# Rework of the DLRM tower's tail: PSUM banks, engine placement and order of work for the last two tiles

A Trainium2 kernel in raw Bass, reviewed for correctness before it was run.

## The reference

~~~python
import numpy as np
import jax
import jax.numpy as jnp
def _softmax(x, axis=-1):
    return jax.nn.softmax(x, axis=axis)
def _gelu(x):
    return jax.nn.gelu(x, approximate=True)
def _silu(x):
    return jax.nn.silu(x)
def _sigmoid(x):
    return jax.nn.sigmoid(x)
def _layernorm(x, axis=-1, eps=1e-05):
    m = jnp.mean(x, axis=axis, keepdims=True)
    v = jnp.var(x, axis=axis, keepdims=True)
    return (x - m) / jnp.sqrt(v + eps)
def _scatter_add(tgt, idx, src, axis=0):
    return tgt.at[idx].add(src)
def _segment_sum(src, seg, n):
    return jax.ops.segment_sum(src, seg, n)
kernel_name = 'mk_dlrm_tower_d1_rec_r8_b9d384'
def setup_inputs(seed: int=0):
    np.random.seed(seed)
    _w = jnp.asarray
    def _rec_inputs():
        import jax
        import jax.numpy as jnp
        _tk = jax.random.key(seed)
        dense_ctx = jax.random.normal(jax.random.fold_in(_tk, 190), (2048, 16), jnp.float32)
        ids = jnp.stack([jax.random.randint(jax.random.fold_in(_tk, 200 + f), (2048,), 0, v, jnp.int32) for f, v in enumerate([1250, 12500, 1000, 1250, 1000, 1000, 1000, 1250, 1000, 1000, 1250, 1250, 12500, 12500, 1000, 12500, 12500, 1250, 1000, 12500, 1250, 12500, 12500, 1250, 1000, 1250, 1000, 1000, 1250, 1000, 1000, 1250])], axis=1)
        tbl_0 = 0.05 * jax.random.normal(jax.random.fold_in(_tk, 500 + 0), (1250, 256), jnp.float32)
        tbl_1 = 0.05 * jax.random.normal(jax.random.fold_in(_tk, 500 + 1), (12500, 256), jnp.float32)
        tbl_2 = 0.05 * jax.random.normal(jax.random.fold_in(_tk, 500 + 2), (1000, 256), jnp.float32)
        tbl_3 = 0.05 * jax.random.normal(jax.random.fold_in(_tk, 500 + 3), (1250, 256), jnp.float32)
        tbl_4 = 0.05 * jax.random.normal(jax.random.fold_in(_tk, 500 + 4), (1000, 256), jnp.float32)
        tbl_5 = 0.05 * jax.random.normal(jax.random.fold_in(_tk, 500 + 5), (1000, 256), jnp.float32)
        tbl_6 = 0.05 * jax.random.normal(jax.random.fold_in(_tk, 500 + 6), (1000, 256), jnp.float32)
        tbl_7 = 0.05 * jax.random.normal(jax.random.fold_in(_tk, 500 + 7), (1250, 256), jnp.float32)
        tbl_8 = 0.05 * jax.random.normal(jax.random.fold_in(_tk, 500 + 8), (1000, 256), jnp.float32)
        tbl_9 = 0.05 * jax.random.normal(jax.random.fold_in(_tk, 500 + 9), (1000, 256), jnp.float32)
        tbl_10 = 0.05 * jax.random.normal(jax.random.fold_in(_tk, 500 + 10), (1250, 256), jnp.float32)
        tbl_11 = 0.05 * jax.random.normal(jax.random.fold_in(_tk, 500 + 11), (1250, 256), jnp.float32)
        tbl_12 = 0.05 * jax.random.normal(jax.random.fold_in(_tk, 500 + 12), (12500, 256), jnp.float32)
        tbl_13 = 0.05 * jax.random.normal(jax.random.fold_in(_tk, 500 + 13), (12500, 256), jnp.float32)
        tbl_14 = 0.05 * jax.random.normal(jax.random.fold_in(_tk, 500 + 14), (1000, 256), jnp.float32)
        tbl_15 = 0.05 * jax.random.normal(jax.random.fold_in(_tk, 500 + 15), (12500, 256), jnp.float32)
        tbl_16 = 0.05 * jax.random.normal(jax.random.fold_in(_tk, 500 + 16), (12500, 256), jnp.float32)
        tbl_17 = 0.05 * jax.random.normal(jax.random.fold_in(_tk, 500 + 17), (1250, 256), jnp.float32)
        tbl_18 = 0.05 * jax.random.normal(jax.random.fold_in(_tk, 500 + 18), (1000, 256), jnp.float32)
        tbl_19 = 0.05 * jax.random.normal(jax.random.fold_in(_tk, 500 + 19), (12500, 256), jnp.float32)
        tbl_20 = 0.05 * jax.random.normal(jax.random.fold_in(_tk, 500 + 20), (1250, 256), jnp.float32)
        tbl_21 = 0.05 * jax.random.normal(jax.random.fold_in(_tk, 500 + 21), (12500, 256), jnp.float32)
        tbl_22 = 0.05 * jax.random.normal(jax.random.fold_in(_tk, 500 + 22), (12500, 256), jnp.float32)
        tbl_23 = 0.05 * jax.random.normal(jax.random.fold_in(_tk, 500 + 23), (1250, 256), jnp.float32)
        tbl_24 = 0.05 * jax.random.normal(jax.random.fold_in(_tk, 500 + 24), (1000, 256), jnp.float32)
        tbl_25 = 0.05 * jax.random.normal(jax.random.fold_in(_tk, 500 + 25), (1250, 256), jnp.float32)
        tbl_26 = 0.05 * jax.random.normal(jax.random.fold_in(_tk, 500 + 26), (1000, 256), jnp.float32)
        tbl_27 = 0.05 * jax.random.normal(jax.random.fold_in(_tk, 500 + 27), (1000, 256), jnp.float32)
        tbl_28 = 0.05 * jax.random.normal(jax.random.fold_in(_tk, 500 + 28), (1250, 256), jnp.float32)
        tbl_29 = 0.05 * jax.random.normal(jax.random.fold_in(_tk, 500 + 29), (1000, 256), jnp.float32)
        tbl_30 = 0.05 * jax.random.normal(jax.random.fold_in(_tk, 500 + 30), (1000, 256), jnp.float32)
        tbl_31 = 0.05 * jax.random.normal(jax.random.fold_in(_tk, 500 + 31), (1250, 256), jnp.float32)
        _rk = jax.random.fold_in(_tk, 7)
        W_top1 = 0.0441942 * jax.random.normal(jax.random.fold_in(_tk, 801), (512, 512), jnp.float32)
        W_top2 = 0.0441942 * jax.random.normal(jax.random.fold_in(_tk, 802), (512, 256), jnp.float32)
        W_top3 = 0.0625 * jax.random.normal(jax.random.fold_in(_tk, 803), (256, 1), jnp.float32)
        b_top1 = jnp.zeros((512,), jnp.float32)
        b_top2 = jnp.zeros((256,), jnp.float32)
        return (dense_ctx, ids, tbl_0, tbl_1, tbl_2, tbl_3, tbl_4, tbl_5, tbl_6, tbl_7, tbl_8, tbl_9, tbl_10, tbl_11, tbl_12, tbl_13, tbl_14, tbl_15, tbl_16, tbl_17, tbl_18, tbl_19, tbl_20, tbl_21, tbl_22, tbl_23, tbl_24, tbl_25, tbl_26, tbl_27, tbl_28, tbl_29, tbl_30, tbl_31, W_top1, b_top1, W_top2, b_top2, W_top3)
    dense_ctx, ids, tbl_0, tbl_1, tbl_2, tbl_3, tbl_4, tbl_5, tbl_6, tbl_7, tbl_8, tbl_9, tbl_10, tbl_11, tbl_12, tbl_13, tbl_14, tbl_15, tbl_16, tbl_17, tbl_18, tbl_19, tbl_20, tbl_21, tbl_22, tbl_23, tbl_24, tbl_25, tbl_26, tbl_27, tbl_28, tbl_29, tbl_30, tbl_31, W_top1, b_top1, W_top2, b_top2, W_top3 = _rec_inputs()
    def _L0_rec_setup():
        import jax, jax.numpy as jnp
        import numpy as np
        B, N, D = (1024, 32, 256)
        key = jax.random.key(seed)
        x = jax.random.normal(key, (B, N, D), dtype=jnp.float32)
        return {'x': x}
    _L0_rec_all = _L0_rec_setup()
    _L0_rec_in = {k: v for k, v in _L0_rec_all.items() if k in ()}
    del _L0_rec_all
    return {'dense_ctx': dense_ctx, 'ids': ids, 'tbl_0': tbl_0, 'tbl_1': tbl_1, 'tbl_2': tbl_2, 'tbl_3': tbl_3, 'tbl_4': tbl_4, 'tbl_5': tbl_5, 'tbl_6': tbl_6, 'tbl_7': tbl_7, 'tbl_8': tbl_8, 'tbl_9': tbl_9, 'tbl_10': tbl_10, 'tbl_11': tbl_11, 'tbl_12': tbl_12, 'tbl_13': tbl_13, 'tbl_14': tbl_14, 'tbl_15': tbl_15, 'tbl_16': tbl_16, 'tbl_17': tbl_17, 'tbl_18': tbl_18, 'tbl_19': tbl_19, 'tbl_20': tbl_20, 'tbl_21': tbl_21, 'tbl_22': tbl_22, 'tbl_23': tbl_23, 'tbl_24': tbl_24, 'tbl_25': tbl_25, 'tbl_26': tbl_26, 'tbl_27': tbl_27, 'tbl_28': tbl_28, 'tbl_29': tbl_29, 'tbl_30': tbl_30, 'tbl_31': tbl_31, 'W_top1': W_top1, 'b_top1': b_top1, 'W_top2': W_top2, 'b_top2': b_top2, 'W_top3': W_top3}
def reference(dense_ctx, ids, tbl_0, tbl_1, tbl_2, tbl_3, tbl_4, tbl_5, tbl_6, tbl_7, tbl_8, tbl_9, tbl_10, tbl_11, tbl_12, tbl_13, tbl_14, tbl_15, tbl_16, tbl_17, tbl_18, tbl_19, tbl_20, tbl_21, tbl_22, tbl_23, tbl_24, tbl_25, tbl_26, tbl_27, tbl_28, tbl_29, tbl_30, tbl_31, W_top1, b_top1, W_top2, b_top2, W_top3):
    import jax
    import jax.numpy as jnp
    def _L0_rec_ref(x):
        import jax, jax.numpy as jnp
        import numpy as np
        B, N, D = (1024, 32, 256)
        b, n, d = x.shape
        iu, ju = jnp.triu_indices(n, k=1)
        dots = jnp.einsum('bnd,bmd->bnm', x, x)
        return dots[:, iu, ju]
    e = jnp.stack([tbl_0[ids[:, 0]], tbl_1[ids[:, 1]], tbl_2[ids[:, 2]], tbl_3[ids[:, 3]], tbl_4[ids[:, 4]], tbl_5[ids[:, 5]], tbl_6[ids[:, 6]], tbl_7[ids[:, 7]], tbl_8[ids[:, 8]], tbl_9[ids[:, 9]], tbl_10[ids[:, 10]], tbl_11[ids[:, 11]], tbl_12[ids[:, 12]], tbl_13[ids[:, 13]], tbl_14[ids[:, 14]], tbl_15[ids[:, 15]], tbl_16[ids[:, 16]], tbl_17[ids[:, 17]], tbl_18[ids[:, 18]], tbl_19[ids[:, 19]], tbl_20[ids[:, 20]], tbl_21[ids[:, 21]], tbl_22[ids[:, 22]], tbl_23[ids[:, 23]], tbl_24[ids[:, 24]], tbl_25[ids[:, 25]], tbl_26[ids[:, 26]], tbl_27[ids[:, 27]], tbl_28[ids[:, 28]], tbl_29[ids[:, 29]], tbl_30[ids[:, 30]], tbl_31[ids[:, 31]]], axis=1)
    z = _L0_rec_ref(e)
    z = z.reshape(z.shape[0], -1)
    h = jnp.concatenate([z, dense_ctx], axis=1)
    h = jnp.maximum(h @ W_top1 + b_top1, 0.0)
    h = jnp.maximum(h @ W_top2 + b_top2, 0.0)
    y = h @ W_top3
    return y
_drawn_inputs = setup_inputs
def setup_inputs(seed=0):
    import zlib
    import numpy as np
    out = dict(_drawn_inputs(seed))
    spreads = {'b_top1': (0.0, 0.1), 'b_top2': (0.0, 0.1)}
    factors = {}
    for name, (base, spread) in spreads.items():
        noise = np.random.default_rng([zlib.crc32(name.encode()), seed]).standard_normal(out[name].shape)
        drawn = base * np.exp(spread * noise) if base else spread * noise
        out[name] = jnp.asarray(drawn.astype(out[name].dtype))
    for name, factor in factors.items():
        out[name] = (out[name] * factor).astype(out[name].dtype)
    return out
~~~

## The kernel before

This version passed the check below.

~~~python
from contextlib import ExitStack
import numpy as np
import concourse.bass as bass
import concourse.mybir as mybir
FIELDS = 32
D = 256
P = 128
BATCH = 2048
CONTEXT = 16
HALF = FIELDS // 2
PAIRS = FIELDS * (FIELDS - 1) // 2
CYCLIC = FIELDS * (HALF - 1)
HIDDEN1 = 512
HIDDEN2 = 256
SMALL_ROWS = 1000
EVEN_FIELDS = [2, 4, 5]
ODD_FIELDS = [6, 8, 9]
SMALL_FIELDS = EVEN_FIELDS + ODD_FIELDS
SMALL = len(SMALL_FIELDS)
SLOTS = SMALL_FIELDS + [f for f in range(FIELDS) if f not in SMALL_FIELDS]
TILES = BATCH // P
def pair_order():
    upper = np.zeros((FIELDS, FIELDS), np.int64)
    rows, cols = np.triu_indices(FIELDS, k=1)
    upper[rows, cols] = upper[cols, rows] = np.arange(PAIRS)
    upper = upper[np.ix_(SLOTS, SLOTS)]
    order = [upper[i, (i + k) % FIELDS] for i in range(FIELDS) for k in range(1, HALF)]
    order += [upper[i, i + HALF] for i in range(HALF)]
    order += list(range(PAIRS, PAIRS + CONTEXT))
    return np.array(order)
def dlrm_tower(nc, dense_ctx, ids, small_ids, tables, w1, b1, w2, b2, w3, out):
    fp32 = mybir.dt.float32
    fp32r = mybir.dt.float32r
    int32 = mybir.dt.int32
    ALU = mybir.AluOpType
    ACT = mybir.ActivationFunctionType
    CHUNKS = D // P
    QUADS = P // FIELDS
    GROUPS = P // QUADS
    FEATURES = PAIRS + CONTEXT
    COLS = FIELDS - 1
    KC = FEATURES // P
    M1 = HIDDEN1 // P
    ZROW = FIELDS + HALF
    SUB = 8
    SP = SMALL_ROWS // SUB
    SP_WIDE = SP // 16 * 16
    EVENS = len(EVEN_FIELDS)
    PAIRED = [list(range(f, min(f + 2, FIELDS))) for f in range(SMALL, FIELDS, 2)]
    ODD_PAIRED = [list(range(f, min(f + 2, SMALL))) for f in range(EVENS, SMALL, 2)]
    UNITS = [(0, unit) for unit in PAIRED + ODD_PAIRED]
    BEGIN = [0, len(UNITS)]
    for later in range(1, TILES):
        UNITS += [(later, unit) for unit in PAIRED]
        BEGIN.append(len(UNITS))
    PLACES = 9
    ACT_UNITS = [0, 2, 4, 6, 8, 10, 12]
    RING = 4
    LOOK_AFTER = [2, 5, 8, 11]
    SPLIT_AFTER = [0, 2, 5, 8]
    EARLY_AFTER = [3, 4, 5, 6]
    FIRST_EARLY_AFTER = [0, 1, 2, 3]
    TURN_FEATURES_AFTER = 6
    PLACE_AFTER = 7
    LATE_LAYER1_AFTER = 11
    LAST_FEATURES_AFTER = 2
    PARTS = 8
    GPP = GROUPS // PARTS
    BANK_GROUPS = GROUPS // 2
    HALVES = 2
    WIDE = 2 * COLS
    LAST_BANKS = 4
    LAST_GROUPS = GROUPS // LAST_BANKS
    AT_ONCE = 2
    STEPS = SUB // AT_ONCE
    IDS_RING = 3
    OUTS = 4 * CHUNKS
    LOOKUPS, FIRST = [], {}
    for step in range(-1, TILES):
        FIRST[step] = len(LOOKUPS)
        n = step + 1
        if step == -1:
            LOOKUPS += [(f, 0, 2) for f in range(EVENS)] + [(EVENS, 1, 2)]
        elif n < TILES and n % 2 == 0:
            LOOKUPS += [(f, n, 2) for f in range(EVENS)]
        elif n < TILES:
            LOOKUPS += [(f, n, min(2, TILES - n)) for f in range(EVENS + (n == 1), SMALL)]
    FIRST[TILES] = len(LOOKUPS)
    PRODUCTS = CHUNKS * SUB * 2
    ctx = ExitStack()
    with ctx:
        def sbuf(name, shape, dt=fp32):
            return ctx.enter_context(nc.sbuf_tensor(name, shape, dt))
        def psum(name, shape):
            return ctx.enter_context(nc.psum_tensor(name, shape, fp32))
        def sem(name):
            return ctx.enter_context(nc.semaphore(name))
        row_ids = sbuf("row_ids", [P, TILES, FIELDS], int32)
        ids_across = sbuf("ids_across", [P, IDS_RING, 2 * P], int32)
        row_numbers = sbuf("row_numbers", [SP, SUB], int32)
        sub_row = sbuf("sub_row", [SP, SUB])
        one_hot = [sbuf(f"one_hot{i}", [SP, SUB, 2 * P], fp32r) for i in range(2)]
        with nc.sbuf_tensor("landed", [SP, SMALL, SUB, 2, D], fp32) as landed:
            pass
        small = sbuf("small", [SP, SMALL, SUB, 2, D], fp32r)
        rows = sbuf("rows", [P, PLACES, 2, D])
        turned = sbuf("turned", [P, CHUNKS, P, FIELDS])
        ahead = sbuf("ahead", [P, SMALL, CHUNKS, 2 * P])
        products = sbuf("products", [P, COLS * (ZROW + 1)])
        area = sbuf("area", [P, SUB * D])
        w1_sb = sbuf("w1_sb", [P, KC, HIDDEN1])
        w2_sb = sbuf("w2_sb", [P, M1, HIDDEN2])
        w3_sb = sbuf("w3_sb", [P, HIDDEN2])
        b1_sb = sbuf("b1_sb", [P, M1])
        b2_sb = sbuf("b2_sb", [P, HIDDEN2])
        ident = sbuf("ident", [P, P])
        y_sb = sbuf("y_sb", [P, TILES])
        quad_ps = psum("quad_ps", [P, LAST_BANKS, 512])
        gram_ps = quad_ps[:, 0:2, :]
        turn_ps = [psum(f"turn_ps{i}", [P, 512]) for i in range(RING - 2)] + [quad_ps[:, b, :] for b in (2, 3)]
        look_ps = psum("look_ps", [P, 512])
        top_ps = psum("top_ps", [P, KC * P])
        features = area[:, 0:FEATURES]
        features_t = area[:, FEATURES:2 * FEATURES].rearrange("p (k s) -> p k s", k=KC)
        hidden1 = area[:, 2 * FEATURES:3 * FEATURES].rearrange("p (m s) -> p m s", m=M1)
        last_h1 = [top_ps, turn_ps[0], turn_ps[2], turn_ps[3]]
        last_h2 = look_ps
        late_h1 = look_ps
        late_h2 = turn_ps[1]
        weighted = area[:, 3 * FEATURES:3 * FEATURES + HIDDEN2]
        y_rows = area[0:TILES, 0:P]
        high_ps = [bank[0:SP, 0:AT_ONCE * D].rearrange("p (r d) -> p r d", r=AT_ONCE)
                   for bank in (gram_ps[:, 1, :], top_ps)]
        square = products[:, 0:COLS * ZROW].rearrange("p (i j) -> p i j", j=ZROW)
        last_features_t = products[:, 0:FEATURES].rearrange("p (k s) -> p k s", k=KC)
        last_hidden1 = products[:, FEATURES:2 * FEATURES].rearrange("p (m s) -> p m s", m=M1)
        diagonal = products[:, :].rearrange("p (i k) -> p i k", k=ZROW + 1)
        row_ids_in = [sem(f"row_ids_in{i}") for i in range(2)]
        ids_across_in = [sem(f"ids_across_in{i}") for i in range(IDS_RING)]
        dense_in = sem("dense_in")
        weights_in = sem("weights_in")
        table_in = [sem(f"table_in{i}") for i in range(SMALL)]
        gathered = [sem(f"gathered{i}") for i in range(PLACES)]
        row_numbers_ready = sem("row_numbers_ready")
        ident_zero = sem("ident_zero")
        ident_ready = sem("ident_ready")
        sub_row_ready = sem("sub_row_ready")
        high_copied = sem("high_copied")
        low_parts = sem("low_parts")
        high_ready = sem("high_ready")
        one_hot_made = sem("one_hot_made")
        looked_up = sem("looked_up")
        look_kept = sem("look_kept")
        act_placed = sem("act_placed")
        dve_placed = sem("dve_placed")
        turn_done = sem("turn_done")
        act_kept = sem("act_kept")
        dve_kept = sem("dve_kept")
        gram_done = sem("gram_done")
        last_gram_done = sem("last_gram_done")
        act_aligned = sem("act_aligned")
        dve_aligned = sem("dve_aligned")
        unfolded = sem("unfolded")
        last_wrapped = sem("last_wrapped")
        dve_picked = sem("dve_picked")
        wrapped = sem("wrapped")
        picked = sem("picked")
        ft_done = sem("ft_done")
        ft_kept = sem("ft_kept")
        h1_done = sem("h1_done")
        last_h1_done = sem("last_h1_done")
        h1_kept = sem("h1_kept")
        late_h1_kept = sem("late_h1_kept")
        h2_done = sem("h2_done")
        h2_kept = sem("h2_kept")
        y_done = sem("y_done")
        y_turned = sem("y_turned")
        y_kept = sem("y_kept")
        y_out = sem("y_out")
        PICKS = 3
        LOADED = KC + 4
        def by_act(n):
            return n - BEGIN[UNITS[n][0]] in ACT_UNITS
        def n_act_kept(n):
            return sum(by_act(m) for m in range(n + 1))
        def n_dve_kept(n):
            return sum(not by_act(m) for m in range(n + 1))
        def n_gathered(n):
            return 16 * sum(len(UNITS[m][1]) for m in range(n % PLACES, n + 1, PLACES))
        def n_ids(n):
            return 16 * (n // IDS_RING + 1)
        block = ctx.enter_context(nc.Block())
        @block.sync
        def _(sp):
            def load_ids(n):
                f, t, tiles = LOOKUPS[n]
                if n >= IDS_RING:
                    sp.wait_ge(one_hot_made, n - IDS_RING + 1)
                sp.dma_start(ids_across[:, n % IDS_RING, 0:tiles * P],
                             small_ids[f, t * P:(t + tiles) * P].partition_broadcast(P),
                             ).then_inc(ids_across_in[n % IDS_RING], 16)
            def load_table(i):
                table = tables[i].rearrange("(p r) d -> p r d", r=SUB)
                sp.dma_start(landed[0:SP_WIDE, i, :, 1, :], table[0:SP_WIDE, :, :]).then_inc(table_in[i], 16)
                sp.dma_start(landed[SP_WIDE:SP, i, :, 1, :], table[SP_WIDE:SP, :, :]).then_inc(table_in[i], 16)
            def load_dense(t):
                if t > 0:
                    sp.wait_ge(ft_done, t)
                sp.dma_start(features[:, PAIRS:FEATURES], dense_ctx[t * P:(t + 1) * P, :]).then_inc(dense_in, 16)
            sp.dma_start(row_ids[:, 0, :], ids[:, 0, :]).then_inc(row_ids_in[0], 16)
            load_ids(0)
            load_table(0)
            load_ids(1)
            load_ids(2)
            load_table(1)
            sp.dma_start(row_ids[:, 1:TILES, :], ids[:, 1:TILES, :]).then_inc(row_ids_in[1], 16)
            load_ids(3)
            load_ids(4)
            for i in range(2, SMALL):
                load_table(i)
            load_dense(0)
            sp.dma_start(w2_sb[:, :, :], w2.rearrange("(k p) n -> p k n", p=P)).then_inc(weights_in, 16)
            sp.dma_start(w3_sb[:, :], w3.rearrange("n a -> (a n)").partition_broadcast(P)).then_inc(weights_in, 16)
            sp.dma_start(b1_sb[:, :], b1).then_inc(weights_in, 16)
            sp.dma_start(b2_sb[:, :], b2.partition_broadcast(P)).then_inc(weights_in, 16)
            for c in range(KC):
                sp.dma_start(w1_sb[:, c, :], w1[c * P:(c + 1) * P, :]).then_inc(weights_in, 16)
            load_ids(5)
            for t in range(TILES):
                if t + 2 in FIRST:
                    for n in range(FIRST[t + 1], FIRST[t + 2]):
                        load_ids(n)
                if t + 1 < TILES:
                    load_dense(t + 1)
            sp.wait_ge(y_kept, 1)
            sp.dma_start(out.rearrange("(t p) a -> t (p a)", p=P), y_rows).then_inc(y_out, 16)
            sp.wait_ge(y_out, 16)
        @block.gpsimd
        def _(pool):
            def gather(n):
                t, unit = UNITS[n]
                if n == 0 or n == BEGIN[1]:
                    pool.wait_ge(row_ids_in[t], 16)
                if n >= PLACES:
                    pool.wait_ge(turn_done, n - PLACES + 1)
                for j, f in enumerate(unit):
                    pool.indirect_dma_start(
                        out=rows[:, n % PLACES, j, :], out_offset=None, in_=tables[f],
                        in_offset=bass.IndirectOffsetOnAxis(ap=row_ids[:, t, f:f + 1], axis=0),
                    ).then_inc(gathered[n % PLACES], 16)
            pool.memset(ident[:, :], 0.0).then_inc(ident_zero, 1)
            pool.wait_ge(ident_zero, 1)
            pool.affine_select(out=ident[:, :], in_=ident[:, :], compare_op=ALU.not_equal, fill=1.0,
                               base=0, pattern=[[-1, P]], channel_multiplier=1).then_inc(ident_ready, 1)
            pool.iota(row_numbers[:, :], pattern=[[1, SUB]], base=0,
                      channel_multiplier=SUB).then_inc(row_numbers_ready, 1)
            for n in range(len(UNITS)):
                gather(n)
        @block.tensor
        def _(pe):
            def turn(n):
                _, unit = UNITS[n]
                pe.wait_ge(gathered[n % PLACES], n_gathered(n))
                if n >= RING:
                    if by_act(n - RING):
                        pe.wait_ge(act_kept, n_act_kept(n - RING))
                    else:
                        pe.wait_ge(dve_kept, n_dve_kept(n - RING))
                for c in range(CHUNKS):
                    for j in range(len(unit)):
                        at = (c * len(unit) + j) * P
                        last = pe.transpose(turn_ps[n % RING][:, at:at + P],
                                            rows[:, n % PLACES, j, c * P:(c + 1) * P], ident[:, :])
                last.then_inc(turn_done, 1)
            def look_up(n, first, end):
                f, _, tiles = LOOKUPS[n]
                width = tiles * P
                if first == 0:
                    pe.wait_ge(one_hot_made, n + 1)
                    if n < SMALL:
                        pe.wait_ge(low_parts, (f + 1) * STEPS)
                    if n > 0:
                        pe.wait_ge(look_kept, n)
                for k in range(first, end):
                    c, r, part = k // (2 * SUB), k // 2 % SUB, k % 2
                    last = pe.matmul(look_ps[:, c * width:(c + 1) * width],
                                     small[:, f, r, part, c * P:(c + 1) * P], one_hot[n % 2][:, r, 0:width],
                                     start=(r == 0 and part == 0), stop=(r == SUB - 1 and part == 1))
                if end == PRODUCTS:
                    last.then_inc(looked_up, 1)
            def gram(t, portion):
                if portion == 0:
                    pe.wait_ge(act_kept, n_act_kept(BEGIN[t + 1] - 1))
                    pe.wait_ge(dve_kept, n_dve_kept(BEGIN[t + 1] - 1))
                    pe.wait_ge(act_placed, t + 1)
                    if t > 0:
                        pe.wait_ge(dve_placed, t)
                    if t > 0:
                        pe.wait_ge(unfolded, t)
                if t == 0 and portion == PARTS // 2:
                    pe.wait_ge(low_parts, SMALL * STEPS)
                for g in range(portion * GPP, (portion + 1) * GPP):
                    at = g % BANK_GROUPS * COLS
                    for c in range(CHUNKS):
                        for q in range(QUADS):
                            s = q * FIELDS + g
                            last = pe.matmul(gram_ps[q * FIELDS:(q + 1) * FIELDS, g // BANK_GROUPS, at:at + COLS],
                                             turned[:, c, s, :], turned[:, c, s, 0:COLS],
                                             start=(c == 0), stop=(c == CHUNKS - 1))
                if portion == PARTS - 1:
                    last.then_inc(gram_done, 1)
            def last_gram(portion):
                t = TILES - 1
                if portion == 0:
                    pe.wait_ge(act_kept, n_act_kept(BEGIN[t + 1] - 1))
                    pe.wait_ge(dve_kept, n_dve_kept(BEGIN[t + 1] - 1))
                    pe.wait_ge(act_placed, t + 1)
                    if t > 0:
                        pe.wait_ge(dve_placed, t)
                    pe.wait_ge(unfolded, t)
                for g in range(portion * GPP, (portion + 1) * GPP):
                    at = g % LAST_GROUPS * WIDE
                    for c in range(CHUNKS):
                        if g // LAST_GROUPS == LAST_BANKS - 1:
                            for q in range(QUADS):
                                s = QUADS * g + q
                                last = pe.matmul(quad_ps[q * FIELDS:(q + 1) * FIELDS, g // LAST_GROUPS, at:at + COLS],
                                                 turned[:, c, s, :], turned[:, c, s, 0:COLS],
                                                 start=(c == 0), stop=(c == CHUNKS - 1))
                            continue
                        for h in range(HALVES):
                            s = QUADS * g + 2 * h
                            pair = turned[:, c, s:s + 2, :]
                            last = pe.matmul(quad_ps[h * 2 * FIELDS:(h + 1) * 2 * FIELDS, g // LAST_GROUPS, at:at + WIDE],
                                             pair.rearrange("d s f -> d (s f)"), pair[:, :, 0:COLS], start=(c == 0), stop=(c == CHUNKS - 1))
                if (portion + 1) * GPP % LAST_GROUPS == 0:
                    last.then_inc(last_gram_done, 1)
            def turn_features(t):
                pe.wait_ge(picked, t * PICKS + 1)
                if t == TILES - 1:
                    pe.wait_ge(dve_picked, 1)
                if t == TILES - 1:
                    pe.wait_ge(y_done, t - 1)
                    pe.wait_ge(ft_kept, t)
                elif t > 0:
                    pe.wait_ge(y_done, t)
                for c in range(KC):
                    if c == KC - 1:
                        if t < TILES - 1:
                            pe.wait_ge(picked, (t + 1) * PICKS)
                        else:
                            pe.wait_ge(picked, t * PICKS + 2)
                            pe.wait_ge(dve_picked, 2)
                        pe.wait_ge(dense_in, (t + 1) * 16)
                    last = pe.transpose(top_ps[:, c * P:(c + 1) * P], features[:, c * P:(c + 1) * P], ident[:, :])
                last.then_inc(ft_done, 1)
            def layer1(t, m):
                if m == 0:
                    pe.wait_ge(ft_kept, t + 1)
                    if t == 0:
                        pe.wait_ge(weights_in, 16 * LOADED)
                    if t == TILES - 2:
                        pe.wait_ge(look_kept, len(LOOKUPS))
                bank = last_h1[m] if t == TILES - 1 else late_h1 if t == TILES - 2 else top_ps
                turned_features = last_features_t if t == TILES - 1 else features_t
                for c in range(KC):
                    last = pe.matmul(bank[:, m * P:(m + 1) * P], w1_sb[:, c, m * P:(m + 1) * P],
                                     turned_features[:, c, :], start=(c == 0), stop=(c == KC - 1))
                if t == TILES - 1:
                    last.then_inc(last_h1_done, 1)
                elif m == M1 - 1:
                    last.then_inc(h1_done, 1)
            def layer2(t):
                bank, hidden = top_ps, hidden1
                if t < TILES - 2:
                    pe.wait_ge(h1_kept, (t + 1) * M1)
                elif t == TILES - 2:
                    pe.wait_ge(late_h1_kept, M1)
                    bank = late_h2
                else:
                    bank, hidden = last_h2, last_hidden1
                for c in range(M1):
                    if t == TILES - 1:
                        pe.wait_ge(h1_kept, (t - 1) * M1 + c + 1)
                    last = pe.matmul(bank[:, 0:HIDDEN2], hidden[:, c, :],
                                     w2_sb[:, c, :], start=(c == 0), stop=(c == M1 - 1))
                last.then_inc(h2_done, 1)
            def turn_all(t):
                for i in range(len(EARLY_AFTER), BEGIN[t + 1] - BEGIN[t]):
                    turn(BEGIN[t] + i)
                    if i == TURN_FEATURES_AFTER:
                        turn_features(t - 1)
                    if t == TILES - 1 and i == LATE_LAYER1_AFTER:
                        layer1(t - 1, 0)
                if t < TILES - 1:
                    for m in range(M1):
                        layer1(t - 1, m)
            def look_between(t, k):
                made = FIRST[t + 1] - FIRST[t]
                for n in range(made):
                    begin, end = (n * (PARTS + 1) + made - 1) // made, ((n + 1) * (PARTS + 1) + made - 1) // made
                    if begin <= k < end:
                        look_up(FIRST[t] + n, PRODUCTS * (k - begin) // (end - begin),
                                PRODUCTS * (k + 1 - begin) // (end - begin))
            pe.wait_ge(ident_ready, 1)
            for i in range(BEGIN[1]):
                turn(i)
                if i in LOOK_AFTER:
                    look_up(LOOK_AFTER.index(i), 0, PRODUCTS)
            for t in range(TILES):
                if t > 0:
                    turn_all(t)
                for k in range(PARTS):
                    look_between(t, k)
                    if t < TILES - 1:
                        gram(t, k)
                    else:
                        last_gram(k)
                    if 0 < t < TILES - 1 and k == 0:
                        layer2(t - 1)
                    early_after = EARLY_AFTER if t > 0 else FIRST_EARLY_AFTER
                    if k in early_after and t + 1 < TILES:
                        turn(BEGIN[t + 1] + early_after.index(k))
                look_between(t, PARTS)
            for m in range(1, M1):
                layer1(TILES - 2, m)
                if m == LAST_FEATURES_AFTER:
                    turn_features(TILES - 1)
            for m in range(M1):
                layer1(TILES - 1, m)
            layer2(TILES - 2)
            layer2(TILES - 1)
            pe.wait_ge(y_done, TILES)
            pe.transpose(top_ps[0:TILES, 0:P], y_sb[:, :], ident[:, :]).then_inc(y_turned, 1)
        @block.scalar
        def _(act):
            def keep_turned(n):
                t, unit = UNITS[n]
                act.wait_ge(turn_done, n + 1)
                if t > 0:
                    act.wait_ge(gram_done, t)
                f = unit[0]
                act.activation(turned[:, :, :, f:f + len(unit)],
                               turn_ps[n % RING][:, 0:CHUNKS * len(unit) * P].rearrange(
                                   "p (c f s) -> p c s f", c=CHUNKS, f=len(unit)), ACT.Copy).then_inc(act_kept, 1)
            def keep_looked_up(n):
                f, _, tiles = LOOKUPS[n]
                act.wait_ge(looked_up, n + 1)
                if n >= FIRST[1]:
                    act.wait_ge(dve_placed, LOOKUPS[n][1] - 1)
                act.activation(ahead[:, f, :, 0:tiles * P],
                               look_ps[:, 0:CHUNKS * tiles * P].rearrange("p (c s) -> p c s", c=CHUNKS),
                               ACT.Copy).then_inc(look_kept, 1)
            def place(t):
                act.wait_ge(look_kept, FIRST[t] if t > 0 else EVENS)
                if t > 0:
                    act.wait_ge(gram_done, t)
                fs, half = (slice(EVENS, SMALL), 1 - t % 2) if t > 0 else (slice(0, EVENS), 0)
                act.activation(turned[:, :, :, fs].rearrange("p c s f -> p f c s"),
                               ahead[:, fs, :, half * P:(half + 1) * P], ACT.Copy).then_inc(act_placed, 1)
            def pick(t):
                act.wait_ge(unfolded, t + 1)
                act.activation(square[:, FIELDS - HALF + 1:COLS, FIELDS:ZROW],
                               square[:, FIELDS - HALF + 1:COLS, 0:HALF], ACT.Copy).then_inc(wrapped, 1)
                act.wait_ge(wrapped, t + 1)
                if t > 0:
                    act.wait_ge(ft_done, t)
                cyclic = features[:, 0:CYCLIC].rearrange("p (i k) -> p i k", i=FIELDS)
                act.activation(cyclic[:, 0:COLS, :], diagonal[:, 0:COLS, 1:HALF], ACT.Copy).then_inc(picked, 1)
                act.activation(cyclic[:, COLS, :], square[:, 0:HALF - 1, COLS], ACT.Copy).then_inc(picked, 1)
                act.activation(features[:, CYCLIC:PAIRS], diagonal[:, 0:HALF, HALF], ACT.Copy).then_inc(picked, 1)
            def align(b):
                act.wait_ge(last_gram_done, b + 1)
                both = quad_ps[:, b, 0:LAST_GROUPS * WIDE].rearrange("p (g h j) -> p h g j", h=2, j=COLS)
                for q in (1, 3):
                    at = slice(q * FIELDS, (q + 1) * FIELDS)
                    act.activation(both[at, 0, :, :], both[at, 1, :, :], ACT.Copy).then_inc(act_aligned, 1)
            def last_pick():
                act.wait_ge(unfolded, TILES)
                act.wait_ge(ft_done, TILES - 1)
                cyclic = features[:, 0:CYCLIC].rearrange("p (i k) -> p i k", i=FIELDS)
                act.activation(cyclic[:, 0:FIELDS - HALF + 1, :], diagonal[:, 0:FIELDS - HALF + 1, 1:HALF],
                               ACT.Copy).then_inc(picked, 1)
                act.activation(features[:, CYCLIC:PAIRS], diagonal[:, 0:HALF, HALF], ACT.Copy).then_inc(picked, 1)
            def keep_features(t):
                act.wait_ge(ft_done, t + 1)
                if 0 < t < TILES - 1:
                    act.wait_ge(h1_done, t)
                act.activation(last_features_t if t == TILES - 1 else features_t, top_ps[:, :].rearrange("p (k s) -> p k s", k=KC),
                               ACT.Copy).then_inc(ft_kept, 1)
            def keep_hidden1(t):
                if t < TILES - 1:
                    act.wait_ge(h1_done, t + 1)
                if t == 0:
                    act.wait_ge(weights_in, 16 * LOADED)
                elif t < TILES - 1:
                    act.wait_ge(h2_done, t)
                hidden = last_hidden1 if t == TILES - 1 else hidden1
                for m in range(M1):
                    if t == TILES - 1:
                        act.wait_ge(last_h1_done, m + 1)
                    bank = last_h1[m] if t == TILES - 1 else top_ps
                    act.activation(hidden[:, m, :], bank[:, m * P:(m + 1) * P], ACT.Relu,
                                   bias=b1_sb[:, m:m + 1]).then_inc(h1_kept, 1)
            def split_high(i):
                act.wait_ge(table_in[i], 32)
                act.activation(small[:, i, :, 0, :], landed[:, i, :, 1, :], ACT.Copy).then_inc(high_ready, 1)
                act.wait_ge(high_ready, i + 1)
                for k in range(STEPS):
                    n = i * STEPS + k
                    if n >= 2:
                        act.wait_ge(low_parts, n - 1)
                    act.activation(high_ps[n % 2], small[:, i, k * AT_ONCE:(k + 1) * AT_ONCE, 0, :],
                                   ACT.Copy).then_inc(high_copied, 1)
            for i in range(BEGIN[1]):
                if i in ACT_UNITS:
                    keep_turned(i)
                if i in SPLIT_AFTER:
                    split_high(SPLIT_AFTER.index(i))
                if i in LOOK_AFTER[:EVENS]:
                    keep_looked_up(LOOK_AFTER.index(i))
                if i == LOOK_AFTER[EVENS]:
                    place(0)
            keep_looked_up(EVENS)
            for i in range(len(SPLIT_AFTER), SMALL):
                split_high(i)
            for t in range(TILES):
                if t > 0:
                    keep_turned(BEGIN[t] + ACT_UNITS[0])
                    keep_turned(BEGIN[t] + ACT_UNITS[1])
                    if FIRST[t] > FIRST[t - 1]:
                        keep_looked_up(FIRST[t] - 1)
                    pick(t - 1)
                    keep_turned(BEGIN[t] + ACT_UNITS[2])
                    keep_turned(BEGIN[t] + ACT_UNITS[3])
                    keep_features(t - 1)
                    keep_turned(BEGIN[t] + ACT_UNITS[4])
                    place(t)
                    keep_turned(BEGIN[t] + ACT_UNITS[5])
                    keep_turned(BEGIN[t] + ACT_UNITS[6])
                    if t < TILES - 1:
                        keep_hidden1(t - 1)
                for n in range(FIRST[t], FIRST[t + 1] - 1):
                    keep_looked_up(n)
            align(0)
            align(2)
            last_pick()
            keep_features(TILES - 1)
            keep_hidden1(TILES - 1)
            act.wait_ge(y_turned, 1)
            act.activation(y_rows, top_ps[0:TILES, 0:P], ACT.Copy).then_inc(y_kept, 1)
        @block.vector
        def _(dve):
            def keep_turned(n):
                t, unit = UNITS[n]
                dve.wait_ge(turn_done, n + 1)
                if t > 0:
                    dve.wait_ge(gram_done, t)
                f = unit[0]
                dve.tensor_copy(turned[:, :, :, f:f + len(unit)],
                                turn_ps[n % RING][:, 0:CHUNKS * len(unit) * P].rearrange(
                                    "p (c f s) -> p c s f", c=CHUNKS, f=len(unit))).then_inc(dve_kept, 1)
            def place_evens(t):
                dve.wait_ge(look_kept, FIRST[t])
                dve.wait_ge(gram_done, t)
                dve.tensor_copy(turned[:, :, :, 0:EVENS].rearrange("p c s f -> p f c s"),
                                ahead[:, 0:EVENS, :, t % 2 * P:(t % 2 + 1) * P]).then_inc(dve_placed, 1)
            def unfold(t):
                dve.wait_ge(gram_done, t + 1)
                if t > 0:
                    dve.wait_ge(picked, t * PICKS)
                grams = gram_ps[:, :, 0:BANK_GROUPS * COLS].rearrange("p b (g j) -> p j b g", j=COLS)
                dve.transpose(square[:, 0:COLS, 0:FIELDS], grams).then_inc(unfolded, 1)
            def align(b):
                dve.wait_ge(last_gram_done, b + 1)
                both = quad_ps[:, b, 0:LAST_GROUPS * WIDE].rearrange("p (g h j) -> p h g j", h=2, j=COLS)
                for q in (1, 3):
                    at = slice(q * FIELDS, (q + 1) * FIELDS)
                    dve.tensor_copy(both[at, 0, :, :], both[at, 1, :, :]).then_inc(dve_aligned, 1)
            def last_unfold():
                dve.wait_ge(picked, (TILES - 1) * PICKS)
                dve.wait_ge(act_aligned, 4)
                dve.wait_ge(dve_aligned, 2)
                dve.wait_ge(last_gram_done, LAST_BANKS)
                grams = quad_ps[:, :, 0:LAST_GROUPS * WIDE].rearrange("p b (g h j) -> p h j b g", h=2, j=COLS)
                dve.transpose(square[:, 0:COLS, 0:FIELDS], grams[:, 0, :, :, :]).then_inc(unfolded, 1)
            def last_pick():
                dve.wait_ge(unfolded, TILES)
                dve.tensor_copy(square[:, FIELDS - HALF + 1:COLS, FIELDS:ZROW],
                                square[:, FIELDS - HALF + 1:COLS, 0:HALF]).then_inc(last_wrapped, 1)
                dve.wait_ge(last_wrapped, 1)
                dve.wait_ge(ft_done, TILES - 1)
                cyclic = features[:, 0:CYCLIC].rearrange("p (i k) -> p i k", i=FIELDS)
                dve.tensor_copy(cyclic[:, FIELDS - HALF + 1:COLS, :],
                                diagonal[:, FIELDS - HALF + 1:COLS, 1:HALF]).then_inc(dve_picked, 1)
                dve.tensor_copy(cyclic[:, COLS, :], square[:, 0:HALF - 1, COLS]).then_inc(dve_picked, 1)
            def keep_late_hidden1():
                dve.wait_ge(h1_done, TILES - 1)
                dve.wait_ge(h2_done, TILES - 2)
                for m in range(M1):
                    dve.tensor_scalar(hidden1[:, m, :], late_h1[:, m * P:(m + 1) * P], b1_sb[:, m:m + 1], 0.0,
                                      ALU.add, ALU.max).then_inc(late_h1_kept, 1)
            def last_layers(t):
                dve.wait_ge(h2_done, t + 1)
                if t == 0:
                    dve.wait_ge(weights_in, 16 * LOADED)
                else:
                    dve.wait_ge(y_done, t)
                bank = last_h2 if t == TILES - 1 else late_h2 if t == TILES - 2 else top_ps
                biased = bank[:, HIDDEN2:2 * HIDDEN2]
                dve.tensor_tensor(biased, bank[:, 0:HIDDEN2], b2_sb[:, :], ALU.add).then_inc(h2_kept, 1)
                dve.wait_ge(h2_kept, t + 1)
                dve.scalar_tensor_tensor(out=weighted, in0=biased, scalar=0.0, in1=w3_sb[:, :],
                                         op0=ALU.max, op1=ALU.mult, accum_out=y_sb[:, t:t + 1]).then_inc(y_done, 1)
            def split_low(i):
                for k in range(STEPS):
                    n, part = i * STEPS + k, slice(k * AT_ONCE, (k + 1) * AT_ONCE)
                    dve.wait_ge(high_copied, n + 1)
                    dve.tensor_tensor(small[:, i, part, 1, :], landed[:, i, part, 1, :], high_ps[n % 2],
                                             ALU.subtract).then_inc(low_parts, 1)
            def make_one_hot(n):
                _, _, tiles = LOOKUPS[n]
                width = tiles * P
                dve.wait_ge(ids_across_in[n % IDS_RING], n_ids(n))
                if n >= 2:
                    dve.wait_ge(looked_up, n - 1)
                for r in range(SUB):
                    last = dve.tensor_scalar(one_hot[n % 2][:, r, 0:width], ids_across[0:SP, n % IDS_RING, 0:width],
                                             sub_row[:, r:r + 1], None, ALU.is_equal)
                last.then_inc(one_hot_made, 1)
            dve.wait_ge(row_numbers_ready, 1)
            dve.tensor_copy(sub_row[:, :], row_numbers[:, :]).then_inc(sub_row_ready, 1)
            dve.wait_ge(sub_row_ready, 1)
            make_one_hot(0)
            make_one_hot(1)
            for i in range(BEGIN[1]):
                if i not in ACT_UNITS:
                    keep_turned(i)
                if i in SPLIT_AFTER:
                    split_low(SPLIT_AFTER.index(i))
                if i in LOOK_AFTER[:2]:
                    make_one_hot(LOOK_AFTER.index(i) + 2)
            make_one_hot(EVENS + 1)
            for i in range(len(SPLIT_AFTER), SMALL):
                split_low(i)
            for t in range(TILES):
                if t > 0:
                    unfold(t - 1)
                    for n in range(BEGIN[t], BEGIN[t + 1]):
                        if not by_act(n):
                            keep_turned(n)
                        if n - BEGIN[t] == PLACE_AFTER:
                            place_evens(t)
                for k, n in enumerate(range(FIRST[t] + 1, FIRST[t + 1] + 1)):
                    if n < len(LOOKUPS):
                        make_one_hot(n)
                    if k == 0 and t > 0:
                        last_layers(t - 1)
            align(1)
            last_unfold()
            last_pick()
            keep_late_hidden1()
            last_layers(TILES - 2)
            last_layers(TILES - 1)
def kernel(**inputs):
    import concourse.bacc as bacc
    from concourse.bass_utils import run_bass_kernel_spmd
    nc = bacc.Bacc("TRN2", target_bir_lowering=False, num_devices=1)
    laid = {name: np.ascontiguousarray(a) for name, a in inputs.items()}
    laid["W_top1"] = np.ascontiguousarray(laid["W_top1"][pair_order()])
    by_slot = laid["ids"][:, SLOTS]
    by_slot[-P:] = by_slot[-P:].reshape(P // FIELDS, FIELDS, -1).transpose(1, 0, 2).reshape(P, -1)
    laid["small_ids"] = np.ascontiguousarray(by_slot[:, :SMALL].T)
    laid["ids"] = np.ascontiguousarray(by_slot.reshape(TILES, P, FIELDS).transpose(1, 0, 2))
    laid["b_top1"] = np.ascontiguousarray(laid["b_top1"].reshape(-1, P).T)
    arrays, aps = {}, {}
    for name, a in laid.items():
        arrays[f"in_{name}"] = a
        aps[name] = nc.dram_tensor(f"in_{name}", a.shape, mybir.dt.from_np(a.dtype), kind="ExternalInput").ap()
    out = nc.dram_tensor("out_y", (BATCH, 1), mybir.dt.float32, kind="ExternalOutput").ap()
    dlrm_tower(nc, aps["dense_ctx"], aps["ids"], aps["small_ids"], [aps[f"tbl_{f}"] for f in SLOTS],
               aps["W_top1"], aps["b_top1"], aps["W_top2"], aps["b_top2"], aps["W_top3"], out)
    r = run_bass_kernel_spmd(nc, [arrays], core_ids=[0])
    return r.results[0]["out_y"]
~~~

## The change

The change shortens the serial end of the kernel. All four banks of the last tile's gram now use the two-sample wide matmul, and the extra alignment of bank 3 is split between ScalarE and VectorE. Layer 1 of tile 14 is spread over three PSUM banks with a completion count per slice, so ScalarE can apply bias and ReLU slice by slice between its other tail work instead of VectorE doing it all at the end. Layer 2 of tile 14 then moves ahead of layer 1 of tile 15.

~~~diff
--- before.py
+++ after.py
@@ -62,9 +62,8 @@
     FIRST_EARLY_AFTER = [0, 1, 2, 3]
     TURN_FEATURES_AFTER = 6
     PLACE_AFTER = 7
     LATE_LAYER1_AFTER = 11
-    LAST_FEATURES_AFTER = 2
     PARTS = 8
     GPP = GROUPS // PARTS
     BANK_GROUPS = GROUPS // 2
     HALVES = 2
@@ -124,9 +123,9 @@
         features_t = area[:, FEATURES:2 * FEATURES].rearrange("p (k s) -> p k s", k=KC)
         hidden1 = area[:, 2 * FEATURES:3 * FEATURES].rearrange("p (m s) -> p m s", m=M1)
         last_h1 = [top_ps, turn_ps[0], turn_ps[2], turn_ps[3]]
         last_h2 = look_ps
-        late_h1 = look_ps
+        late_h1 = [look_ps, turn_ps[0], turn_ps[1], look_ps]
         late_h2 = turn_ps[1]
         weighted = area[:, 3 * FEATURES:3 * FEATURES + HIDDEN2]
         y_rows = area[0:TILES, 0:P]
         high_ps = [bank[0:SP, 0:AT_ONCE * D].rearrange("p (r d) -> p r d", r=AT_ONCE)
@@ -168,8 +167,9 @@
         ft_done = sem("ft_done")
         ft_kept = sem("ft_kept")
         h1_done = sem("h1_done")
         last_h1_done = sem("last_h1_done")
+        late_h1_done = sem("late_h1_done")
         h1_kept = sem("h1_kept")
         late_h1_kept = sem("late_h1_kept")
         h2_done = sem("h2_done")
         h2_kept = sem("h2_kept")
@@ -320,15 +320,8 @@
                     pe.wait_ge(unfolded, t)
                 for g in range(portion * GPP, (portion + 1) * GPP):
                     at = g % LAST_GROUPS * WIDE
                     for c in range(CHUNKS):
-                        if g // LAST_GROUPS == LAST_BANKS - 1:
-                            for q in range(QUADS):
-                                s = QUADS * g + q
-                                last = pe.matmul(quad_ps[q * FIELDS:(q + 1) * FIELDS, g // LAST_GROUPS, at:at + COLS],
-                                                 turned[:, c, s, :], turned[:, c, s, 0:COLS],
-                                                 start=(c == 0), stop=(c == CHUNKS - 1))
-                            continue
                         for h in range(HALVES):
                             s = QUADS * g + 2 * h
                             pair = turned[:, c, s:s + 2, :]
                             last = pe.matmul(quad_ps[h * 2 * FIELDS:(h + 1) * 2 * FIELDS, g // LAST_GROUPS, at:at + WIDE],
@@ -360,15 +353,19 @@
                     if t == 0:
                         pe.wait_ge(weights_in, 16 * LOADED)
                     if t == TILES - 2:
                         pe.wait_ge(look_kept, len(LOOKUPS))
-                bank = last_h1[m] if t == TILES - 1 else late_h1 if t == TILES - 2 else top_ps
+                bank = last_h1[m] if t == TILES - 1 else late_h1[m] if t == TILES - 2 else top_ps
+                if t == TILES - 2 and m == M1 - 1:
+                    pe.wait_ge(late_h1_kept, 1)
                 turned_features = last_features_t if t == TILES - 1 else features_t
                 for c in range(KC):
                     last = pe.matmul(bank[:, m * P:(m + 1) * P], w1_sb[:, c, m * P:(m + 1) * P],
                                      turned_features[:, c, :], start=(c == 0), stop=(c == KC - 1))
                 if t == TILES - 1:
                     last.then_inc(last_h1_done, 1)
+                elif t == TILES - 2:
+                    last.then_inc(late_h1_done, 1)
                 elif m == M1 - 1:
                     last.then_inc(h1_done, 1)
             def layer2(t):
                 bank, hidden = top_ps, hidden1
@@ -423,13 +420,12 @@
                         turn(BEGIN[t + 1] + early_after.index(k))
                 look_between(t, PARTS)
             for m in range(1, M1):
                 layer1(TILES - 2, m)
-                if m == LAST_FEATURES_AFTER:
-                    turn_features(TILES - 1)
+            turn_features(TILES - 1)
+            layer2(TILES - 2)
             for m in range(M1):
                 layer1(TILES - 1, m)
-            layer2(TILES - 2)
             layer2(TILES - 1)
             pe.wait_ge(y_done, TILES)
             pe.transpose(top_ps[0:TILES, 0:P], y_sb[:, :], ident[:, :]).then_inc(y_turned, 1)
         @block.scalar
@@ -468,12 +464,12 @@
                 cyclic = features[:, 0:CYCLIC].rearrange("p (i k) -> p i k", i=FIELDS)
                 act.activation(cyclic[:, 0:COLS, :], diagonal[:, 0:COLS, 1:HALF], ACT.Copy).then_inc(picked, 1)
                 act.activation(cyclic[:, COLS, :], square[:, 0:HALF - 1, COLS], ACT.Copy).then_inc(picked, 1)
                 act.activation(features[:, CYCLIC:PAIRS], diagonal[:, 0:HALF, HALF], ACT.Copy).then_inc(picked, 1)
-            def align(b):
+            def align(b, quarters=(1, 3)):
                 act.wait_ge(last_gram_done, b + 1)
                 both = quad_ps[:, b, 0:LAST_GROUPS * WIDE].rearrange("p (g h j) -> p h g j", h=2, j=COLS)
-                for q in (1, 3):
+                for q in quarters:
                     at = slice(q * FIELDS, (q + 1) * FIELDS)
                     act.activation(both[at, 0, :, :], both[at, 1, :, :], ACT.Copy).then_inc(act_aligned, 1)
             def last_pick():
                 act.wait_ge(unfolded, TILES)
@@ -501,8 +497,13 @@
                         act.wait_ge(last_h1_done, m + 1)
                     bank = last_h1[m] if t == TILES - 1 else top_ps
                     act.activation(hidden[:, m, :], bank[:, m * P:(m + 1) * P], ACT.Relu,
                                    bias=b1_sb[:, m:m + 1]).then_inc(h1_kept, 1)
+            def keep_late_hidden1(m):
+                act.wait_ge(late_h1_done, m + 1)
+                act.wait_ge(h2_done, TILES - 2)
+                act.activation(hidden1[:, m, :], late_h1[m][:, m * P:(m + 1) * P], ACT.Relu,
+                               bias=b1_sb[:, m:m + 1]).then_inc(late_h1_kept, 1)
             def split_high(i):
                 act.wait_ge(table_in[i], 32)
                 act.activation(small[:, i, :, 0, :], landed[:, i, :, 1, :], ACT.Copy).then_inc(high_ready, 1)
                 act.wait_ge(high_ready, i + 1)
@@ -542,10 +543,15 @@
                         keep_hidden1(t - 1)
                 for n in range(FIRST[t], FIRST[t + 1] - 1):
                     keep_looked_up(n)
             align(0)
+            keep_late_hidden1(0)
             align(2)
+            align(3, (3,))
+            keep_late_hidden1(1)
+            keep_late_hidden1(2)
             last_pick()
+            keep_late_hidden1(3)
             keep_features(TILES - 1)
             keep_hidden1(TILES - 1)
             act.wait_ge(y_turned, 1)
             act.activation(y_rows, top_ps[0:TILES, 0:P], ACT.Copy).then_inc(y_kept, 1)
@@ -570,19 +576,18 @@
                 if t > 0:
                     dve.wait_ge(picked, t * PICKS)
                 grams = gram_ps[:, :, 0:BANK_GROUPS * COLS].rearrange("p b (g j) -> p j b g", j=COLS)
                 dve.transpose(square[:, 0:COLS, 0:FIELDS], grams).then_inc(unfolded, 1)
-            def align(b):
+            def align(b, quarters=(1, 3)):
                 dve.wait_ge(last_gram_done, b + 1)
                 both = quad_ps[:, b, 0:LAST_GROUPS * WIDE].rearrange("p (g h j) -> p h g j", h=2, j=COLS)
-                for q in (1, 3):
+                for q in quarters:
                     at = slice(q * FIELDS, (q + 1) * FIELDS)
                     dve.tensor_copy(both[at, 0, :, :], both[at, 1, :, :]).then_inc(dve_aligned, 1)
             def last_unfold():
                 dve.wait_ge(picked, (TILES - 1) * PICKS)
-                dve.wait_ge(act_aligned, 4)
-                dve.wait_ge(dve_aligned, 2)
-                dve.wait_ge(last_gram_done, LAST_BANKS)
+                dve.wait_ge(act_aligned, 5)
+                dve.wait_ge(dve_aligned, 3)
                 grams = quad_ps[:, :, 0:LAST_GROUPS * WIDE].rearrange("p b (g h j) -> p h j b g", h=2, j=COLS)
                 dve.transpose(square[:, 0:COLS, 0:FIELDS], grams[:, 0, :, :, :]).then_inc(unfolded, 1)
             def last_pick():
                 dve.wait_ge(unfolded, TILES)
@@ -593,14 +598,8 @@
                 cyclic = features[:, 0:CYCLIC].rearrange("p (i k) -> p i k", i=FIELDS)
                 dve.tensor_copy(cyclic[:, FIELDS - HALF + 1:COLS, :],
                                 diagonal[:, FIELDS - HALF + 1:COLS, 1:HALF]).then_inc(dve_picked, 1)
                 dve.tensor_copy(cyclic[:, COLS, :], square[:, 0:HALF - 1, COLS]).then_inc(dve_picked, 1)
-            def keep_late_hidden1():
-                dve.wait_ge(h1_done, TILES - 1)
-                dve.wait_ge(h2_done, TILES - 2)
-                for m in range(M1):
-                    dve.tensor_scalar(hidden1[:, m, :], late_h1[:, m * P:(m + 1) * P], b1_sb[:, m:m + 1], 0.0,
-                                      ALU.add, ALU.max).then_inc(late_h1_kept, 1)
             def last_layers(t):
                 dve.wait_ge(h2_done, t + 1)
                 if t == 0:
                     dve.wait_ge(weights_in, 16 * LOADED)
@@ -656,11 +655,11 @@
                         make_one_hot(n)
                     if k == 0 and t > 0:
                         last_layers(t - 1)
             align(1)
+            align(3, (1,))
             last_unfold()
             last_pick()
-            keep_late_hidden1()
             last_layers(TILES - 2)
             last_layers(TILES - 1)
 def kernel(**inputs):
     import concourse.bacc as bacc
~~~

## The check

The check is the build for the chip, then a run in the instruction-level simulator with its race detector on. The run must end, and the outputs must be finite and agree with the reference within bounds. The ways it can end:

A. it passes
B. a data race: two accesses to the same memory (SBUF, PSUM or DRAM) that nothing orders, a PSUM bank conflict among them
C. a semaphore race: a wait that different increments can meet, or an increment or clear that is not ordered with a wait and can change what the wait sees
D. deadlock or hang: instructions wait on each other for ever, whether the build finds the cycle, the simulator stops, or the run times out
E. NaN or inf turns up in an output or on the way
F. wrong values: finite, but they differ from the reference by more than the check allows
G. a read of memory that was never written or still holds another tile's data, or an access out of bounds
H. the build refuses the kernel: no space, an operand or instruction that the hardware rules do not allow, or a check of the builder such as low-precision accumulation
I. the chip stops the program with an error

## The review, before the run

Only the tail is touched: tile 15's gram, tile 14's layers 1 and 2, and the start of tile 15's layers.

**Bank reuse by `late_h1 = [look_ps, turn_ps[0], turn_ps[1], look_ps]`.**
- Tile 15's units are 197 to 209. `turn_ps[0]` last holds 208 and `turn_ps[1]` last holds 209. `last_gram(0)` waits for every `act_kept` and `dve_kept`, and slices 1 and 2 follow it on PE, so both banks are drained.
- Slice 0 waits `look_kept, len(LOOKUPS)`.
- Slice 3 returns to `look_ps` while ScalarE may be reading slice 0 there. `pe.wait_ge(late_h1_kept, 1)` orders the whole bank, not only the columns.
- `layer2(14)` writes `turn_ps[1]`, which held slice 2. `pe.wait_ge(late_h1_kept, M1)` covers that.
- `layer1(15, 1)` writes `turn_ps[0]` over slice 1's columns. It now follows `layer2(14)`, so the same wait protects it.
- `layer2(15)` overwrites `look_ps` after slice 3 was kept, again by that wait.

**Counts.**
- `late_h1_done` gets four increments from PE, and ScalarE waits for 1, 2, 3 and 4.
- `h1_done` now ends at 14. The highest remaining waits are `keep_hidden1(13)` and `keep_features(14)`, both 14.
- `h2_done` reaches 14 in `layer2(13)` during tile 14. `act.wait_ge(h2_done, TILES - 2)` is therefore met, and it protects `hidden1` from being overwritten early.
- `act_aligned` gets 2+2+1 = 5 and `dve_aligned` gets 2+1 = 3, matching `last_unfold`. The dropped `last_gram_done` wait is implied by both `align(3, ...)` calls.
- `h1_kept` is 56 after tile 13, and `layer2(15)` waits for 57 to 60. That is unchanged.

**Cycles.**
- PE stops at slice 3 for ScalarE's `keep_late_hidden1(0)`. That needs only `last_gram_done` 1, `late_h1_done` 1 and `h2_done` 14, all issued earlier on PE.
- `turn_features(15)` needs both last picks. These need `last_unfold`, which needs the eight alignments, which need only the gram.
- `keep_late_hidden1(3)` sits after ScalarE's `last_pick` and needs slice 3, issued before `turn_features(15)`. ScalarE's `last_pick` needs `ft_done` 15, set in `turn_all(15)`.
- `layer2(14)` then needs `late_h1_kept` 4, and `layer1(15, 0)` needs `ft_kept` 16. No wait points back.

**Bank 3 layout.** Eight groups of `WIDE` = 62 take 496 of 512 columns. Odd quarters hold their own gram in columns 31 to 61 of each group. Aligning quarters 1 and 3 moves it to columns 0 to 30, where `grams[:, 0, ...]` reads. Sample index 4g+q is the same as in the replaced narrow path, so the id permutation still fits. Every column read by the copy is written by the wide matmul.

**Accumulation bits.** `start=(c == 0)` for halves 0 and 1 falls in different quadrants, and each group ends before the next begins.

**Other reuse.**
- `turn_features(15)` writes `top_ps` after `y_done` 14 and `ft_kept` 15.
- Banks 2 and 3 are reused by `layer1(15, 2)` and `layer1(15, 3)` after `picked` and `dve_picked`, both later than `last_unfold`.
- `last_layers(14)` uses `turn_ps[1]` while PE writes other banks.
- `b1_sb` is already awaited by ScalarE at tile 0.

**Numerics.** Bias plus ReLU on ScalarE is the same function as VectorE's add and max, and it is already used for the other tiles.

**Least trusted place.** `align(3, (3,))` on ScalarE and `align(3, (1,))` on VectorE both wake on `last_gram_done` 4 and touch PSUM bank 3 together. The bytes are disjoint: partitions 96–127 against 32–63. The Trainium skill's PSUM page says collisions are per bank and 32-partition quadrant, and that different quadrants of one bank ran clean. By that rule the pair is legal. Only a checker that ignores partitions would object, and the old code has no such pair as a precedent.

Chances: A 82%, B 10%, C 1%, D 2%, E 0.5%, F 2%, G 1%, H 1%, I 0.5%.

Forecast: A

## The result

The version passed the check. It also gave the right result on a Trainium2 chip.

## An earlier try

An earlier version of this change failed with a data race:

~~~text
PsumBankConflict: PSUM bank conflict (core 0): PE WRITE(look_ps) and the earlier Activation READ(look_ps) both use PSUM bank 6, partitions 0-31, and nothing orders them: the earlier instruction is Activation instruction #340 and engine PE is only synchronized with Activation instructions through #337. Two engines may not access one 2048-byte PSUM bank within the same 32-partition quadrant at the same time, reads included and whether or not their bytes overlap (here partitions 0-127 on Activation and 0-127 on PE): the bank is one single-ported RAM per partition and the hardware does not arbitrate. On trn2 the NEFF runs to completion and NRT reports TRAINIUM_NC_ERROR_TYPE_PSUM_COLLISION (NRT_EXEC_COMPLETED_WITH_ERR, code 1004), a colliding read can return corrupted data and a colliding Activation or DVE write is mostly dropped; measured for every pairing of a PE write, an Activation read or write and a DVE read or write in one block, clean across quadrants and across banks. Order the two with a semaphore wait, or put them on different banks. (neuron-cc's scheduler fences such pairs, in a pass concourse does not run; Tile serializes the accesses to each PSUM bank.)
[cut]
~~~

From that version to this one:

~~~diff
--- before.py
+++ after.py
@@ -124,7 +124,7 @@
         hidden1 = area[:, 2 * FEATURES:3 * FEATURES].rearrange("p (m s) -> p m s", m=M1)
         last_h1 = [top_ps, turn_ps[0], turn_ps[2], turn_ps[3]]
         last_h2 = look_ps
-        late_h1 = look_ps
+        late_h1 = [look_ps, turn_ps[0], turn_ps[1], look_ps]
         late_h2 = turn_ps[1]
         weighted = area[:, 3 * FEATURES:3 * FEATURES + HIDDEN2]
         y_rows = area[0:TILES, 0:P]
@@ -354,7 +354,9 @@
                         pe.wait_ge(weights_in, 16 * LOADED)
                     if t == TILES - 2:
                         pe.wait_ge(look_kept, len(LOOKUPS))
-                bank = last_h1[m] if t == TILES - 1 else late_h1 if t == TILES - 2 else top_ps
+                bank = last_h1[m] if t == TILES - 1 else late_h1[m] if t == TILES - 2 else top_ps
+                if t == TILES - 2 and m == M1 - 1:
+                    pe.wait_ge(late_h1_kept, 1)
                 turned_features = last_features_t if t == TILES - 1 else features_t
                 for c in range(KC):
                     last = pe.matmul(bank[:, m * P:(m + 1) * P], w1_sb[:, c, m * P:(m + 1) * P],
@@ -499,7 +501,7 @@
             def keep_late_hidden1(m):
                 act.wait_ge(late_h1_done, m + 1)
                 act.wait_ge(h2_done, TILES - 2)
-                act.activation(hidden1[:, m, :], late_h1[:, m * P:(m + 1) * P], ACT.Relu,
+                act.activation(hidden1[:, m, :], late_h1[m][:, m * P:(m + 1) * P], ACT.Relu,
                                bias=b1_sb[:, m:m + 1]).then_inc(late_h1_kept, 1)
             def split_high(i):
                 act.wait_ge(table_in[i], 32)
~~~

## Why

The riskiest place is `look_ps`, where ScalarE reads slice 0 of tile 14's layer 1 and PE later writes slice 3. An earlier try, with all four slices there, shows how it breaks.

**One bank for every slice failed.** In that try `late_h1 = look_ps` served all four slices. ScalarE read each slice after waiting on `late_h1_done`, and nothing held PE back from writing later slices into the same bank meanwhile. The slices use different columns, but the tool reports PE WRITE(look_ps) against Activation READ(look_ps) in bank 6, "whether or not their bytes overlap". It adds that PE is "only synchronized with Activation instructions through #337" while the read is #340.

Counting ScalarE's operations gives the same picture. `last_gram(0)` waits for the last `act_kept`. Two copies of `align(0)` follow, and the next operation is `keep_late_hidden1(0)`. That #340 is this read is an inference from the count.

**What orders it now.** `late_h1 = [look_ps, turn_ps[0], turn_ps[1], look_ps]` puts slices 1 and 2 in banks that no slice-0 reader touches. Slice 3 returns to `look_ps`, and PE first executes `pe.wait_ge(late_h1_kept, 1)`. Only ScalarE increments that semaphore, in order, so 1 means slice 0 was read.

The two borrowed banks are free. Tile 15 has units 197 to 209. The last user of `turn_ps[0]` is 208 and of `turn_ps[1]` is 209, and `last_gram(0)` waits for the keeping of both.

**The value 1 matters.** Had the new wait asked for `M1`, PE would wait there before issuing slice 3. ScalarE's fourth increment stands after `act.wait_ge(late_h1_done, m + 1)` with m = 3, which needs slice 3. Each would wait for the other (not run).

**Later reuse.** `layer2(14)` waits `late_h1_kept, M1` before writing `turn_ps[1]`, which held slice 2. `layer1(15, 1)` into `turn_ps[0]` and `layer2(15)` into `look_ps` come later on PE. So all four reads are over by then.

**The shared alignment of bank 3.** ScalarE copies partitions 96–127 and VectorE 32–63, perhaps at once. The PSUM page of the Trainium skill makes the unit of conflict the bank and 32-partition quadrant, so these are two units. The detector accepted the pair.

`dve.wait_ge(act_aligned, 5)` then orders ScalarE's bank-3 copy before VectorE's transpose. The copies are 2 + 2 + 1. Left at 4, it would be met before the bank-3 copy, and the transpose would read that quadrant unordered (not run). The dropped wait on `last_gram_done` is repeated inside VectorE's own `align(3, (1,))`.

**Numbers.** With the wide matmul an odd quarter's own gram lies in columns 31 to 61 of each group. Both `align(3, ...)` calls together move it to columns 0 to 30 in quarters 1 and 3, where `grams[:, 0, :, :, :]` reads.

**Not settled.** The printed tool text is cut and does not say which slice's matmul conflicted. The repair changed the banks and added the wait together, so no run isolates the wait at slice 3. Its need follows from the bank rule.

## On a chip

The race detector judges accesses by what orders them and by its own model of bank conflicts, so the concurrent bank-3 copies in different quadrants rest on the PSUM page of the Trainium skill, which measured such pairs as clean on trn2. The version also gave the right result on a Trainium2 chip; how often the two copies really overlapped there is not shown.

## The review in hindsight

The forecast was right. The deciding step was the one on slice 3: "`pe.wait_ge(late_h1_kept, 1)` orders the whole bank, not only the columns." That is exactly the rule on which the earlier try failed, and the review treated the bank, not the bytes, as the thing to protect.

It gave a data race 10%, called the bank-3 pair its least trusted place, and noted that only a checker that ignores partitions would object. The tool text speaks of "the same 32-partition quadrant", so the detector does count partitions, and the pass agrees. The counts 5 and 3 for the alignments and the walk through PE's and ScalarE's order closed the hang.

## What to carry to other kernels

When a reader on another engine starts to drain a PSUM result slice by slice, check the bank against the writer's next slices: disjoint columns of one bank still conflict within a 32-partition quadrant. Put the next slices in other banks whose last users are ordered before them, or wait for the reader before returning to the bank. When work is split between two engines, recount each engine's increments against the final wait. Two engines that nothing orders may access one bank only in different quadrants, so check the partitions of both.
